# A change to a kernel

A Trainium2 kernel in raw Bass. Each change is traced through the code before it is run; then its result is given, and at the end why.

## The inputs

From the reference program:

~~~python
kernel_name = 'mk_gps_d2_gnn_r16_2d9c27'
~~~

The reference program's inputs, by name, type and shape:

~~~text
x: float32 [625, 1024]
src: int32 [20625]
dst: int32 [20625]
edge_type_8: int32 [20625]
L0_gnn_weight: float32 [8, 1024, 1024]
L0_gnn_root: float32 [1024, 1024]
L0_gnn_bias: float32 [1024]
L0_gnn_w_gate: float32 [2048, 1024]
L0_gnn_b_gate: float32 [1024]
L0_mix_W_qkv: float32 [3072, 1024]
L0_mix_b_qkv: float32 [3072]
L0_mix_W_proj: float32 [1024, 1024]
L0_mix_b_proj: float32 [1024]
L0_mix_proj_mat: float32 [64, 64]
L0_ffn_ln_g: float32 [1024]
L0_ffn_ln_b: float32 [1024]
L0_ffn_w1: float32 [256, 1024]
L0_ffn_w2: float32 [1024, 256]
L1_gnn_W: float32 [1024, 1024]
L1_gnn_b: float32 [1024]
L1_mix_Wq: float32 [1024, 1024]
L1_mix_bq: float32 [1024]
L1_mix_Wk: float32 [1024, 1024]
L1_mix_bk: float32 [1024]
L1_mix_Wv: float32 [1024, 1024]
L1_mix_bv: float32 [1024]
L1_mix_Wo: float32 [1024, 1024]
L1_mix_bo: float32 [1024]
L1_mix_P: float32 [64, 64]
L1_ffn_Wg_s: float32 [128, 1024]
L1_ffn_Wu_s: float32 [128, 1024]
L1_ffn_Wd_s: float32 [1024, 128]
L1_ffn_Wg: float32 [8, 128, 1024]
L1_ffn_Wu: float32 [8, 128, 1024]
L1_ffn_Wd: float32 [8, 1024, 128]
L1_ffn_Wr: float32 [8, 1024]
L1_ffn_rb: float32 [8]
~~~

## The kernel

This version passes the check below. Parts that the changes do not touch are left out, as marked.

~~~python
import itertools
import numpy as np
import concourse.bass as bass
from concourse import mybir
from concourse.alu_op_type import AluOpType as ALU
F32 = mybir.dt.float32
F32R = mybir.dt.float32r
F16 = mybir.dt.float16
BF16 = mybir.dt.bfloat16
I32 = mybir.dt.int32
I16 = mybir.dt.int16
U16 = mybir.dt.uint16
ACT = mybir.ActivationFunctionType
AX = mybir.AxisListType
NODES, D = 625, 1024
P, T = 125, 5
KT = D // 128
REL = 8
EDGES, EC = 20625, 165
NBUCKET = REL * T
GROUP = 256
NGROUP = (EDGES + NBUCKET * (GROUP - 1)) // GROUP
# ... lines 23 to 27 left out
NP2 = 626
C1, C2 = 500, 125
# ... lines 30 to 39 left out
NSL = 8
B_PRE0, B_PROJ0, B_PRE1, B_PROJ1, NBIAS = 0, 10, 12, 20, 22
def build(nc, a, out):
    PE, DVE, ALE, POOL, SP = nc.tensor, nc.vector, nc.scalar, nc.gpsimd, nc.sync
    sems = {}
    def S(name):
        if name not in sems:
            sems[name] = nc.alloc_semaphore(name)
        return sems[name]
# ... lines 49 to 54 left out
    def at(name, shape, dt, offset):
        return nc.alloc_sbuf_tensor_at(name, shape, dt, offset=offset)
# ... lines 57 to 61 left out
    R_RING = region(T * 2048)
    R_EXTRA = region(20480)
# ... lines 64 to 74 left out
    ring = at("ring", [P, T, 512], F32, R_RING)
    ps = nc.alloc_psum_tensor("ps", [128, 8, 512], F32)
# ... lines 77 to 83 left out
    ident = const("ident", [128, 128], F32)
# ... lines 85 to 90 left out
    R_EARLY = cpl[0]
# ... lines 92 to 95 left out
    def small(name, shape, dt):
        o = spl[0]
        n = int(np.prod(shape[1:])) * mybir.dt.size(dt)
        spl[0] += n + (-n) % 32
        assert spl[0] <= R_SMALL + 2560, name
        return at(name, shape, dt, o)
# ... lines 102 to 111 left out
    rgam = small("rgam", [128, 2], F32)
    qcur = small("qcur", [128, 1], I32)
    qcand = small("qcand", [128, 1], I32)
    q_rank, q_cand, q_took, q_top, q_part = (
        small(n, [128, 1], F32) for n in ("q_rank", "q_cand", "q_took", "q_top", "q_part"))
    qs = small("qs", [128, 1], F32)
    p_iota = small("p_iota", [128, 1], F32)
# ... lines 119 to 124 stand in the diff
    phase_no = [0]
    def meet():
        phase_no[0] += 1
# ... lines 128 to 140 left out
    def dma(dst, src, name, eng=None):
        (eng or ALE).dma_start(dst, src).then_inc(S(name), 16)
# ... lines 143 to 146 left out
    def wait(eng, *marks):
        for name, v in marks:
            eng.wait_ge(S(name), v)
    stream = a["stream"]
    def load_chunk(c, q, shift=0):
        SP.wait_ge(S("split_done"), c + 1)
        SP.dma_start(w_stage[:, q % NST, :],
                     stream[bass.ds(c + shift, 1)].rearrange("a p f -> p (a f)")).then_inc(S(f"landed{q % NST}"), 16)
    def load_block(c, q, base, s):
# ... lines 156 to 162 stand in the diff
            for q in range(NSL):
# ... lines 164 to 169 stand in the diff
    def load_x(eng, m):
        eng.dma_start(nat[:, m, :], a["x"][m * P:(m + 1) * P, :]).then_inc(S(f"ld_x{m}"), 16)
    ed_src, ed_dst, ed_typ = (at(n, [P, EC], I32, R_A + 50176 - (i + 1) * 672) for i, n in enumerate(("ed_src", "ed_dst", "ed_typ")))
    bd = at("a0_bd", [128, 128], F32, R_KV + 544)
    for m in range(3):
        load_x(SP, m)
# ... lines 176 to 178 left out
        load_chunk(c, c)
    for nm, dst in (("src", ed_src), ("dst", ed_dst), ("typ", ed_typ)):
        SP.dma_start(dst[:], a[nm].rearrange("(p c) -> p c", c=EC)).then_inc(S("ld_edges"), 16)
# ... lines 182 to 188 stand in the diff
    POOL.iota(p_iota_i[:], pattern=[[0, 1]], base=0, channel_multiplier=1)
    POOL.memset(ident[:], 0.0)
    POOL.memset(ones[:], 1.0)
    POOL.memset(zero[:], 0.0)
    POOL.drain()
    POOL.affine_select(out=ident[:], in_=ident[:], compare_op=ALU.not_equal, fill=1.0, base=0,
                       pattern=[[-1, 128]], channel_multiplier=1)
    POOL.affine_select(out=ltri[:], in_=ones[:], compare_op=ALU.is_gt, fill=0.0, base=0,
                       pattern=[[1, 128]], channel_multiplier=-1)
    POOL.drain().then_inc(S("consts"), 1)
    POOL.sem_inc(S("split_done"), NST)
    POOL.wait_ge(S("ld_x2"), 16)
    for m in (3, 4):
        load_x(POOL, m)
    def split_chunk(c, q, turn):
        POOL.wait_ge(S(f"landed{q % NST}"), 16 * turn)
        POOL.wait_ge(S("w_used"), c + 1)
        POOL.tensor_tensor(w_hi[:, q, :], w_stage[:, q % NST, :], zero[:].to_broadcast([128, 512]),
                           ALU.add).then_inc(S("hi_done"), 1)
        POOL.wait_ge(S("hi_done"), c + 1)
# ... lines 209 to 216 left out
    def split_low(c, q):
        POOL.wait_ge(S("hi_done"), c + 1)
        POOL.tensor_tensor(w_lo[:, q, :], w_stage[:, q % NST, :], w_hi[:, q, :].bitcast(F32),
# ... lines 220 to 229 stand in the diff
        split_chunk(c, c % NSL, c // NST + 1)
    split_rounds(C_BACK + (-C_BACK) % NSL, C_PROJ + KT)
    POOL.wait_ge(S("feed_full"), KT)
    for g in range(2):
        POOL.dma_start(z[:, :, g * 512:(g + 1) * 512], pre[2 + g].rearrange("t p f -> p t f")).then_inc(S("ld_z"), 16)
    for c in range(C_PROJ + KT, C_L1):
        split_low(c, c % NSL)
    POOL.wait_ge(S("split_done"), NST + C_L1 + NSL)
# ... lines 238 to 240 left out
    def split_act(c):
        ALE.wait_ge(S(f"landed{c % NST}"), 16 * (c // NST + 1))
        ALE.wait_ge(S("w_used"), c + 1)
        ALE.activation(w_hi[:, c % NSL, :], w_stage[:, c % NST, :], ACT.Copy).then_inc(S("hi_done"), 1)
# ... lines 245 to 248 left out
    PE.sem_inc(S("w_used"), NSL)
# ... lines 250 to 259 left out
    DVE.sem_inc(S("bank_free"), T)
# ... lines 261 to 279 left out
    def transpose_split(src, width, nk, hi, lo):
        free = []
        for k in range(nk):
# ... lines 283 to 285 left out
            for m in range(T):
                dst = ps[0:width, b, m * P:(m + 1) * P] if m < 4 else ps[0:width, b + 1, 0:P]
# ... lines 288 to 298 left out
        PE.matmul(dst, l_hi, r_hi, start=first, stop=False)
        PE.matmul(dst, l_hi, r_lo, start=False, stop=False)
        return PE.matmul(dst, l_lo, r_hi, start=False, stop=last)
    def dense_pe(g, c0, g0, extra_wait=None, between=None, freed=(1, 2, 3, 4, 5)):
        for k in range(KT):
            if extra_wait:
                extra_wait(k)
            PE.wait_ge(S("split_done"), NST + c0 + g * KT + k + 1)
            for m in range(T):
                if k == 0:
                    PE.wait_ge(S("bank_free"), (g + g0) * T + freed[m])
                last = three(ps[0:P, m, :], xt_hi[:, k, m * P:(m + 1) * P], xt_lo[:, k, m * P:(m + 1) * P],
                             w_hi[:, k, :], w_lo[:, k, :], k == 0, k == KT - 1)
                if m == T - 1:
                    last.then_inc(S("w_used"), 1)
                elif k == KT - 1:
                    last.then_inc(S("bank_full"), 1)
                if between:
                    between(k, m)
    def dense_pe_rows(g, c0, g0):
        for m in range(T):
            PE.wait_ge(S("bank_free"), (g + g0) * T + m + 1)
            for k in range(KT):
                if m == 0:
                    PE.wait_ge(S("split_done"), NST + c0 + g * KT + k + 1)
                last = three(ps[0:P, m, :], xt_hi[:, k, m * P:(m + 1) * P], xt_lo[:, k, m * P:(m + 1) * P],
                             w_hi[:, k, :], w_lo[:, k, :], k == 0, k == KT - 1)
                if m == T - 1:
                    last.then_inc(S("w_used"), 1)
# ... lines 328 to 330 left out
    EVEN = ((0, 314), (314, 312))
    def dense_turned(g, c0, g0, turned_before, between):
        for s in range(KT):
            b = s // 2
            PE.wait_ge(S("split_done"), NST + c0 + g * KT + s + 1)
            if s % 2 == 0:
                PE.wait_ge(S("bank_free"), (g + g0) * T + (5 if turned_before else 4) if b == 1 else
                           (g + g0) * T + (3 if turned_before else 2) if b == 0 else (g + g0 + 1) * T + b - 1)
            for kk in range(4):
                k = 4 * (s % 2) + kk
                f = slice(kk * 128, kk * 128 + 128)
                for h, (h0, hn) in enumerate(EVEN):
                    last = three(ps[:, 2 * (b % 2) + h, 0:hn], w_hi[:, s, f], w_lo[:, s, f], xt_hi[:, k, h0:h0 + hn],
                                 xt_lo[:, k, h0:h0 + hn], k == 0, k == KT - 1)
                    if kk == 3 and h == 1:
# ... lines 346 to 352 stand in the diff
            for m in rows:
                if k == 0:
                    PE.wait_ge(S("bank_free"), g0 * T + m + 1)
                last = three(ps[0:P, m, :], xt_hi[:, k, m * P:(m + 1) * P], xt_lo[:, k, m * P:(m + 1) * P],
                             w_hi[:, k, :], w_lo[:, k, :], k == 0, k == KT - 1)
                if m == T - 1:
                    last.then_inc(S("w_used"), 1)
# ... lines 360 to 362 left out
    def wait_bank(eng, g, m, c0, g0):
        if m < T - 1:
            eng.wait_ge(S("bank_full"), (g + g0) * (T - 1) + m + 1)
        else:
            eng.wait_ge(S("w_used"), NSL + c0 + (g + 1) * KT)
# ... lines 368 to 388 stand in the diff
    kv = at("a0_kv", [128, 130], F32, R_KV)
    DVE.memset(kv[:], 0.0)
# ... lines 391 to 480 left out
    for rows in ((0, 1), (2, 3, 4)):
        if rows[0]:
            PE.wait_ge(S("x_low"), T)
        for k in range(KT):
            PE.wait_ge(S("split_done"), NST + k + 1)
            for m in rows:
                if k == 0:
                    PE.wait_ge(S("bank_free"), m + 1)
                last = three(ps[0:P, m, :], xt_hi[:, k, m * P:(m + 1) * P], xt_lo[:, k, m * P:(m + 1) * P],
                             w_hi[:, k, :], w_lo[:, k, :], k == 0, k == KT - 1)
                if m == T - 1:
                    last.then_inc(S("w_used"), 1)
# ... lines 493 to 525 left out
    SC_GROUPS, HI_GROUPS = 2, 4
# ... lines 527 to 548 left out
    def bucket_counts(evacuate):
# ... lines 550 to 568 left out
        half = NBUCKET // 2
# ... lines 570 to 661 left out
    def scatter_act(c, j):
# ... lines 663 to 665 left out
        ALE.activation(sc_col[j][:], sc_lo[j][:], ACT.Copy, scale=e_col1[:, bass.ds(c, 1)]).then_inc(S("sc_scaled"), 1)
# ... lines 667 to 681 left out
    def hist_copy(g, gm):
# ... lines 683 to 685 left out
        ALE.activation(counts[gm][:, C1:NB], b1, ACT.Copy).then_inc(S("hi_rest"), 1)
        ALE.activation(counts[gm][:, 0:C1], b4, ACT.Copy).then_inc(S("hi_main"), 1)
    def hist_dve_add(g, gm, packed):
        bucket = nc.s_assert_within((packed >> (6 * gm)) & 63, 0, NBUCKET - 1,
                                    skip_runtime_bounds_check_because="a bucket's number is below NBUCKET")
# ... lines 691 to 701 left out
    def hist_pe(g, gm):
        hist_pe_rest(g - 1, (gm - 1) % 4)
        for j in range(2):
            q = 2 * gm + j
            PE.wait_ge(S("hi_dve"), g * 2 + j + 1)
            if j == 0:
# ... lines 708 to 714 stand in the diff
        mk = bucket_sums(mk)
        evacuate(1)
        split_low_dve(21, 24)
        mk = group_buckets(mk)
        dense(2)
        mk = pack_buckets(mk)
        positions(evacuate)
# ... lines 722 to 745 left out
        def scatter_step(i):
            def between(k, m):
                for j in range(sc_per):
                    if j * T // sc_per == m:
                        scatter_pe((i * KT + k) * sc_per + j, j)
            return between
        SC0, LEAD = 4, 6
# ... lines 753 to 768 left out
        for i in range(SC_GROUPS):
            for k in range(KT):
                for j in range(sc_per):
# ... lines 772 to 778 stand in the diff
        DVE.tensor_copy(slot[:, :, 0:NCHUNK], slot_ps.rearrange("p (a c) -> p a c", a=2))
        DVE.drain()
        DVE.sem_inc(S("hi_add"), 4)
# ... lines 782 to 784 left out
        HI0 = SC0 + SC_GROUPS
        assert HI0 + HI_GROUPS == G_PRE0
        per = NGROUP // HI_GROUPS
        assert per * HI_GROUPS == NGROUP and per * 4 == KT * T * 3
        def hist_of(h, s_):
# ... lines 790 to 795 stand in the diff
        first_of = [{first_step(h, k): k for k in range(KT)} for h in range(HI_GROUPS)]
        def hist_step(h):
            def between(k, m):
                n = hist_of(h, k * T + m)
                if n is not None:
                    hist_pe(h * per + n, (h * per + n) % 4)
            return between
# ... lines 803 to 808 left out
        for h in range(HI_GROUPS):
            if h < HI_GROUPS - 1:
                load_bias(h + HI0)
            else:
                r = B_PRE0 + G_PRE0 - 1
                ALE.dma_start(last_pre[:], a["bias"][r:r + 1, :].rearrange("(o g) f -> o g f", o=1).to_broadcast(
                    [P, T, 512])).then_inc(S("st_last"), 16)
            for n in range(per):
                if chunk_at(h, n):
                    split_act(chunk_at(h, n))
                hist_copy(h * per + n, (h * per + n) % 4)
        for n in range(2):
# ... lines 821 to 827 stand in the diff
                    hist_dve_hot(g + 2, (g + 2) % 4)
                if chunk_at(h, n):
# ... lines 830 to 833 left out
    dense_to_pre(G_PRE0, B_PRE0, beside)
    def last_evacuate(m):
# ... lines 836 to 838 left out
        DVE.tensor_tensor(last_pre[:, m, :], last_pre[:, m, :], ps[0:P, m, :], ALU.add).then_inc(S("bank_free"), 1)
# ... lines 840 to 843 left out
    qkf = at("a0_qkf", [P, 2, T, 128], F32, R_RING)
    qt = at("a0_qt", [128, 2, NODES], F32, R_RING + 5120)
    vx = at("a0_vx", [P, T, 130], F32, R_EARLY)
# ... lines 847 to 852 left out
    w1 = at("w1", [128, KT, FFN0], F32, R_EXTRA)
    w2 = at("w2", [128, FFN0 // 128, D], F32, R_EXTRA + 8192)
    bias_p = at("bias_proj0", [P, 2, 512], F32, R_EXTRA + 16384)
    lng = at("lng", [P, D], F32, R_EXTRA)
    lnb = at("lnb", [P, D], F32, R_EXTRA + D * 4)
    w1q = at("w1q", [128, KT, FFN0], BF16, R_RING)
    w2q = at("w2q", [128, FFN0 // 128, D], BF16, R_RING + 4096)
# ... lines 860 to 872 stand in the diff
    load_head(SP, 0, first=True)
    for m in range(T):
        SP.wait_ge(S("bank_free"), G_PRE0 * T + m + 1)
        SP.dma_start(pre[G_PRE0 - 1, m], last_pre[:, m, :]).then_inc(S("st_last"), 16)
    SP.wait_ge(S("st_last"), 16 + 16 * T)
    for g in range(2):
        SP.dma_start(nat[:, :, g * 512:(g + 1) * 512], pre[g].rearrange("t p f -> p t f")).then_inc(S(f"ld_u{g}"), 16)
# ... lines 880 to 882 left out
    def sp_late(c):
        if c == C_PROJ - 4:
            SP.wait_ge(S("a0_st"), 16 * (REL - 1))
            SP.wait_ge(S("c_sum"), REL)
            SP.dma_start(ao[:, :, 0:7 * 128], ao_dram[:, :, 0:7 * 128]).then_inc(S("ld_ao"), 16)
        if C_PROJ - 3 <= c < C_PROJ + 2:
            m = c - (C_PROJ - 3)
            SP.dma_start(x1[:, m, :], a["x"][m * P:(m + 1) * P, :]).then_inc(S("ld_res"), 16)
        if c == C_PROJ + 2:
            SP.wait_ge(S("mt_ready"), 1 + 16 * REL)
            SP.dma_start(w1[:], a["w1t"]).then_inc(S("ld_w"), 16)
        if c == C_PROJ + 3:
            SP.dma_start(w2[:], a["w2t"]).then_inc(S("ld_w"), 16)
# ... lines 896 to 898 left out
        if c == C_GATE + 4:
            SP.wait_ge(S("wq_done"), 2)
            SP.dma_start(lng[:], a["ln_g"].to_broadcast([P, D])).then_inc(S("ld_ln"), 16)
            SP.dma_start(lnb[:], a["ln_b"].to_broadcast([P, D])).then_inc(S("ld_ln"), 16)
# ... lines 903 to 922 left out
    c0, g0 = done["chunks"], done["groups"]
    many = PE.value_load(flag_i[0:1, 0:1], min_val=0, max_val=1)
    def feed_pe(src, k, n):
        if n >= 2:
            PE.wait_ge(S("feed_lo"), n - 1)
        for m in range(T):
            dst = ps[:, 5 + n % 2, m * P:(m + 1) * P] if m < 4 else ps[:, 7, 128 * (n % 2):128 * (n % 2) + P]
# ... lines 930 to 933 left out
    def feed_act(k, n):
        ALE.wait_ge(S("feed_full"), n + 1)
        ALE.activation(xt_hi[:, k, 0:C1], ps[:, 5 + n % 2, 0:C1], ACT.Copy)
        ALE.activation(xt_hi[:, k, C1:NODES], ps[:, 7, 128 * (n % 2):128 * (n % 2) + P], ACT.Copy).then_inc(S("feed_hi"), 1)
    def feed_dve(k, n):
        DVE.wait_ge(S("feed_hi"), n + 1)
        DVE.tensor_tensor(xt_lo[:, k, 0:C1], ps[:, 5 + n % 2, 0:C1], xt_hi[:, k, 0:C1].bitcast(F32), ALU.subtract)
        DVE.tensor_tensor(xt_lo[:, k, C1:NODES], ps[:, 7, 128 * (n % 2):128 * (n % 2) + P],
                          xt_hi[:, k, C1:NODES].bitcast(F32), ALU.subtract).then_inc(S("feed_lo"), 1)
    def ag_bank(i):
        return 5 + i % 3, *halves[i % 2]
    def counts_pe(r):
        PE.wait_ge(S("a_hi"), r + 1)
        for i in range(2):
            bank, h0, hn = ag_bank(i)
            PE.wait_ge(S("ag_free"), r * 18 + i + 1)
            def add(a16, t, first, last):
                return PE.matmul(ps[:, bank, 0:hn], ones16[0:P, :], a16[:, t, h0:h0 + hn], start=first, stop=last)
            for t in range(T - 1):
                add(a_hi, t, t == 0, False)
            with PE.If(many):
                PE.wait_ge(S("a_ready"), r + 1)
# ... lines 956 to 972 stand in the diff
                t_ = PE.matmul(dst, qt[:, i, m * P:(m + 1) * P], bd[:], start=True, stop=True)
        t_.then_inc(S("a0_B"), 1)
    def att_pe_c(r):
        PE.wait_ge(S("a0_E"), r + 1)
        for m in range(T):
            dst = ps[:, 5, m * P:(m + 1) * P] if m < 4 else ps[:, 6, 0:P]
            PE.transpose(dst, qkf[:, 0, m, :], ident[0:P, 0:P])
# ... lines 980 to 992 left out
    def relation_pe(r, more):
        PE.wait_ge(S("a0_Dd"), r + 1)
        for i in range(2, 18):
            bank, h0, hn = ag_bank(i)
            PE.wait_ge(S("ag_free"), r * 18 + i + 1)
            k = i // 2 - 1
            dst = ps[:, bank, 0:hn]
# ... lines 1000 to 1008 left out
                t_ = agg(xn_lo, a_hi, t, False, t == T - 1)
            t_.then_inc(S("ag_full"), 1)
# ... lines 1011 to 1018 stand in the diff
            if m == T - 1 and k == 3 and not more:
                PE.wait_ge(S("ld_ao"), 16)
# ... lines 1021 to 1023 left out
        dense_pe(r * 2, c0, g0, mean_ready, beside_first)
# ... lines 1025 to 1031 left out
    with PE.Fori(0, REL - 1) as r:
        relation_pe(r, True)
    with PE.Fori(REL - 1, REL) as r:
        relation_pe(r, False)
    def relation_act(r):
        for i in range(2, 18):
            h0, hn = halves[i % 2]
# ... lines 1039 to 1046 stand in the diff
        ALE.wait_ge(S("a0_C"), r + 1)
        ALE.activation(qft[:, 0:C1], ps[:, 5, 0:C1], ACT.Copy).then_inc(S("a0_Ca"), 1)
    xn32 = at("xn32", [P, T, D], F32, R_XN)
    def norm_again(m):
        ALE.activation(xn32[:, m, :], x1[:, m, :], ACT.Identity, scale=r_first[:, m:m + 1], bias=m_first[:, m:m + 1])
        ALE.activation(x1[:, m, :], x1[:, m, :], ACT.Identity, scale=r_first1[:, m:m + 1],
                       bias=m_first[:, m:m + 1]).then_inc(S("x_again"), 1)
    with ALE.Fori(0, REL - 1) as r:
        relation_act(r)
        ALE.wait_ge(S("a0_Dd"), r + 2)
        ALE.dma_start(ao_dram[:, :, bass.ds(r * 128, 128)], qkf[:, 0]).then_inc(S("a0_st"), 16)
# ... lines 1058 to 1071 left out
    def counts_dve(r):
        for i in range(2):
            bank, h0, hn = ag_bank(i)
            DVE.wait_ge(S("ag_full"), r * 18 + i + 2)
            DVE.tensor_scalar(rcnt[:, h0:h0 + hn], ps[:, bank, 0:hn], 1.0, None, ALU.max).then_inc(S("ag_free"), 1)
# ... lines 1077 to 1086 stand in the diff
        DVE.tensor_reduce(mx[:, :, 8:10], ps[0:P, 7, 0:256].rearrange("p (i t f) -> p i t f", i=2, f=64), AX.X, ALU.max)
        DVE.drain()
        for i in range(2):
            DVE.tensor_tensor(qkf[:, i, 0:4, :].rearrange("p t (s f) -> p (t s) f", s=2),
                              ps[0:P, 5 + i, :].rearrange("p (t f) -> p t f", f=64),
                              mx[:, i, 0:8].unsqueeze(2).to_broadcast([P, 8, 64]), ALU.subtract)
        DVE.tensor_tensor(qkf[:, :, 4, :].rearrange("p i (s f) -> p i s f", s=2),
                          ps[0:P, 7, 0:256].rearrange("p (i s f) -> p i s f", i=2, f=64),
                          mx[:, :, 8:10].unsqueeze(3).to_broadcast([P, 2, 2, 64]), ALU.subtract).then_inc(S("a0_Bd"), 1)
# ... lines 1096 to 1117 left out
    def relation_dve(r, more, early=None):
        DVE.wait_ge(S("rcnt"), r + 1)
        def low(j):
            h0, hn = halves[j % 2]
            DVE.wait_ge(S("mt_hi"), r * 16 + j + 1)
            DVE.tensor_tensor(xt_lo[:, j // 2, h0:h0 + hn], mtmp[j % 4][:, 0:hn],
                              xt_hi[:, j // 2, h0:h0 + hn].bitcast(F32), ALU.subtract).then_inc(S("mt_ready"), 1)
        for j in range(16):
            i = j + 2
            bank, h0, hn = ag_bank(i)
# ... lines 1128 to 1139 left out
        if more:
# ... lines 1141 to 1143 left out
            DVE.tensor_tensor(o, o, adj[:, bass.ds(r * T * NB, T * NB)], ALU.add).then_inc(S("c_sum"), 1)
# ... lines 1145 to 1147 left out
        for gg in range(2):
# ... lines 1149 to 1157 left out
            for m in range(T):
                wait_bank(DVE, r * 2 + gg, m, c0, g0)
                u_ = nat[:, m, gg * 512:(gg + 1) * 512]
                DVE.wait_ge(S("bank_free"), (r * 2 + g0) * T + T)
                DVE.tensor_tensor(u_, u_, ps[0:P, m, :], ALU.add).then_inc(S("bank_free"), 1)
# ... lines 1163 to 1174 left out
    c0, g0 = done["chunks"], done["groups"]
# ... lines 1176 to 1184 left out
    dense_pe(0, c0, g0, lambda k: PE.wait_ge(S("feed_lo"), k + 1), proj_first)
# ... lines 1186 to 1193 left out
    MAGIC = 1.5 * 2.0 ** 23
# ... lines 1195 to 1198 left out
    for i, w in enumerate((w1, w2)):
        wf = w[:].rearrange("p k f -> p (k f)")
        ALE.activation(wf, wf, ACT.Copy, scale=rgam[:, i:i + 1], bias=MAGIC).then_inc(S("w_round"), 1)
    for i, (w, wq) in enumerate(((w1, w1q), (w2, w2q))):
        ALE.wait_ge(S("w_clip"), i + 1)
        ALE.activation(wq[:].rearrange("p k f -> p (k f)"), w[:].rearrange("p k f -> p (k f)"), ACT.Copy,
                       bias=-MAGIC).then_inc(S("wq_done"), 1)
# ... lines 1206 to 1229 left out
        DVE.tensor_tensor(o, o, ps[0:P, m, :], ALU.add).then_inc(S("bank_free"), 1)
# ... lines 1231 to 1264 left out
        DVE.tensor_tensor(z[:, m, c], nat[:, m, c], ps[0:P, m, :], ALU.mult).then_inc(S("bank_free"), 1)
# ... lines 1266 to 1337 left out
    ROUNDS = 5
    RANKED = (D, FFN0)
    def find_rank(h, width, rank, beside=None):
# ... lines 1341 to 1343 left out
        first = RANKED.index(width) * (ROUNDS + 1)
# ... lines 1345 to 1450 left out
        def count_dve(name, i, keys, beside=None):
# ... lines 1452 to 1513 left out
    def quant_product(h, hq, width, hqt, product):
        nk = width // 128
        back = {}
        def front(m):
# ... lines 1518 to 1521 left out
            wait(PE, sig(ALE.activation(hq[:, m, :], h[:, m, :], ACT.Copy, bias=-MAGIC), "act_step"))
# ... lines 1523 to 1564 left out
    def round_gl(m):
# ... lines 1566 to 1569 left out
        ALE.activation(glq[:, m, :], gl[:, m, :], ACT.Copy, bias=-MAGIC).then_inc(S("gl_done"), 1)
    def turn_gl(m):
# ... lines 1572 to 1578 left out
        ALE.activation(glt[:, :, m * P:(m + 1) * P],
                       ps16[:, 6 + m % 2, 0:FFN0].rearrange("p (k n) -> p k n", k=FFN0 // 128)[:, :, 0:P],
                       ACT.Copy).then_inc(S("gl_copied"), 1)
# ... lines 1582 to 1655 left out
    ct_hi = at("ct_hi", [P, T, NP2], F32R, R_EXTRA + 2048)
    ct_lo = [at(f"ct_lo{k}", [P, NP2], F32R, R_A + 2 * T * D * 4 + k * 2560 if k < 3 else R_EXTRA + 2048 + 12544 + (k - 3) * 2528)
             for k in range(T)]
    c_nat = at("c_nat", [P, T, NODES], F32, R_NAT)
    h_nat = [at(f"h_nat{h}", [P, T, 512], F32, R_XN + h * 10240) for h in range(2)]
    hp_lo = [at(f"hp_lo{h}", [P, T, 512], F32R, R_XN + h * 10240) for h in range(2)]
    hp_hi = [at(f"hp_hi{h}", [P, T, 512], F32R, R_NAT + h * 10240) for h in range(2)]
# ... lines 1663 to 1669 stand in the diff
    qf_early = at("a1_qf0", [128, NP2], F32, R_XN + 12800)
    vx_even = at("a1_vx0", [P, T, 130], F32, R_XN + 15328)
    qt_late_even = at("a1_qt2", [128, 2, NP2], F32, R_NAT + 10240)
    vx_late_even = at("a1_vx2", [P, T, 130], F32, R_NAT + 15360)
    qt_late_odd = at("a1_qt3", [128, 2, NP2], F32, R_RING)
# ... lines 1675 to 1681 stand in the diff
        return (qt_late_odd if h % 2 else qt_late_even) if h >= HALF else qt_odd if h % 2 else qt_even
    def vx_of(h):
        return vx_odd if h % 2 else vx_late_even if h >= HALF else vx_even
# ... lines 1685 to 1688 left out
    c0, g0 = done["chunks"], done["groups"]
# ... lines 1690 to 1699 left out
    def stored1(n):
        for m in range(T):
            SP.wait_ge(S(f"stl1_{m}"), 16 * n + 16)
    def load_qk(h):
        if h <= HALF:
            for m in ((h % HALF,) if h % HALF < 3 else (3, 4)):
                SP.wait_ge(S(f"stl1_{m}"), 16 * (3 if h < HALF else 5) + 16)
        else:
            stored1(6)
        if h >= 2:
            SP.wait_ge(S("a1_B"), h - 1)
        for i in range(2):
            SP.dma_start(qt_of(h)[:, i, 0:NODES], pre_t[2 * i + h // HALF, h % HALF]).then_inc(S(f"a1_qk{h % 2}"), 16)
    def load_v(h):
        stored1(1 if h < HALF else 6)
        if h >= 2:
            SP.wait_ge(S("a1_C"), h - 1)
# ... lines 1717 to 1731 left out
    for m in range(T):
        ALE.sem_inc(S(f"stl1_{m}"), 16)
    def load_bias1(g):
        ALE.wait_ge(S("bank_free"), (g + g0) * T + T)
# ... lines 1736 to 1745 stand in the diff
    down_var(1)
    tile_norm(0, AGAIN)
    tile_norm(1, AGAIN)
# ... lines 1749 to 1771 left out
    def att1_pe(s):
        if s in B_STEP:
            h = B_STEP.index(s)
            qt = qt_of(h)
            PE.wait_ge(S(f"a1_qk{h % 2}"), h // 2 * 32 + 32)
            if h == HALF:
                for m in range(T):
                    PE.wait_ge(S(f"stl1_{m}"), 16 * 6 + 16)
# ... lines 1780 to 1784 left out
            for m in range(T):
                dst = ps[0:P, 5, m * 128:(m + 1) * 128] if m < 4 else ps[0:P, 7, 384:512]
# ... lines 1787 to 1804 left out
    def ct_pe(k):
        PE.wait_ge(S("ct_done"), k + 1)
        for t in range(T):
            dst = ps[0:P, 5, t * P:(t + 1) * P] if t < 4 else ps[0:P, 6, 0:P]
            t_ = PE.transpose(dst, c_nat[:, t, k * P:(k + 1) * P], ident[0:P, 0:P])
        t_.then_inc(S("ct_full"), 1)
    def beside_step(g, s):
        if g == 1 and s < T:
            ct_pe(s)
        att1_pe(g * KT + s)
    def beside_pre1(g):
        def between(k, m):
            if m == T - 1:
                beside_step(g, k)
        return between
    def agg1_pe(n):
# ... lines 1821 to 1823 left out
        PE.wait_ge(S("bank_free"), (h + G_AGG) * T + m + 1)
# ... lines 1825 to 1842 left out
    for rows in ((0, 1), (2, 3), (4,)):
        PE.wait_ge(S("x_low"), AGAIN + rows[-1] + 1)
        PE.wait_ge(S("down_free"), 6 if rows[0] == 0 else 2 * T)
# ... lines 1846 to 1852 stand in the diff
        agg1_pe(n)
        att1_pe(S_AGG + n)
# ... lines 1855 to 1858 left out
    dense_pe(0, C_P1, G_P1, lambda k: PE.wait_ge(S("feed_lo"), FEED1 + k + 1), beside_proj1)
# ... lines 1860 to 1863 left out
    dense_part(C_P1 + KT, G_P1 + 1, (2, 3, 4), beside_last)
    def store1(g):
# ... lines 1866 to 1875 stand in the diff
        if h == 1:
            ALE.wait_ge(S("a1_C"), HEADS2 - 1)
        for m in range(T):
            ALE.wait_ge(S("bank_free"), (6 + h + g0 + 1) * T + m + 1)
            ALE.activation(hp_hi[h][:, m, :], h_nat[h][:, m, :], ACT.Copy, scale=dis[:, m:m + 1]).then_inc(S("hp_hi"), 1)
# ... lines 1881 to 1894 left out
    def evac_pre1(g):
        DVE.wait_ge(S("ld_bl1"), 16 * NATURAL1.index(g) + 16)
        if g - 1 in TURNED1:
            for m in range(T):
                DVE.wait_ge(S(f"stl1_{m}"), 16 * g + 16)
        for m in range(T):
            wait_bank(DVE, g, m, c0, g0)
            if g < 6:
                DVE.wait_ge(S(f"stl1_{m}"), 16 * g + 16)
                o = ring[:, m, :]
            else:
                o = h_nat[g - 6][:, m, :]
# ... lines 1907 to 1925 stand in the diff
                                      ALU.mult, ALU.subtract)
        if m == T - 1:
            t_.then_inc(S("hp_ready"), 1)
    def att1_dve(s):
        if s in B_STEP:
            h = B_STEP.index(s)
# ... lines 1932 to 1962 left out
    def agg1_dve(n):
# ... lines 1964 to 1969 left out
        DVE.scalar_tensor_tensor(o, ps[0:P, m, :], dis[:, m:m + 1], o, ALU.mult, ALU.add).then_inc(S("bank_free"), 1)
# ... lines 1971 to 2021 left out
    def proj1_evac(g, m):
        wait_bank(DVE, g, m, C_P1, G_P1)
        o = x1[:, m, g * 512:(g + 1) * 512]
        DVE.tensor_tensor(o, o, ps[0:P, m, :], ALU.add).then_inc(S("bank_free"), 1)
# ... lines 2026 to 2052 left out
    H_ROUTER = ((0, 314, 4), (314, 312, 7))
    def router_pe(i):
        h0, hn, bank = H_ROUTER[i]
# ... lines 2056 to 2059 left out
    def router_copy(i):
        h0, hn, bank = H_ROUTER[i]
        DVE.wait_ge(S("router"), i + 1)
        DVE.tensor_copy(lgt[:, h0:h0 + hn], ps[0:NEXP, bank, 0:hn]).then_inc(S("logits"), 1)
# ... lines 2064 to 2087 left out
    c0, g0 = done["chunks"], done["groups"]
# ... lines 2089 to 2135 left out
    for g in range(G_UP + 1):
# ... lines 2137 to 2152 left out
        for m in range(T):
            s_ = sil[n_sil % 4]
# ... lines 2155 to 2182 left out
    c0, g0 = done["chunks"], done["groups"]
# ... lines 2184 to 2204 left out
    for h in range(2):
        for m in range(T):
# ... lines 2207 to 2211 left out
            for f, (b, e) in enumerate(cols):
# ... lines 2213 to 2215 left out
                eng = (ALE, SP)[n_part[0] % 2]
# ... lines 2217 to 2220 left out
                DVE.sem_inc(S("bank_free"), 1)
    for eng in (ALE, SP):
        eng.wait_ge(S("st_out"), 16 * n_part[0])
def kernel(**inputs):
# ... lines 2225 to 2236 left out
    stream = np.concatenate(
# ... lines 2238 to 2242 left out
    bias = np.concatenate([v[n] for n in ("L0_gnn_bias", "L0_gnn_b_gate", "L0_mix_b_qkv", "L0_mix_b_proj", "L1_gnn_b",
# ... lines 2244 to 2260 left out
~~~

## The check

Each version is built for the chip and then run in the instruction-level simulator with its race detector on. The run must end, and the outputs must be finite and agree with the reference within bounds. A version can fail by a data race, a semaphore race, a deadlock, NaN or inf, wrong values, a read of memory that it has not written, or a refusal by the build. The simulator fills memory that was never written with NaN and refuses most reads of bytes that still belong to an earlier tile.

## Change 1, to the kernel above

~~~diff
--- before.py
+++ after.py
@@ -119,6 +119,7 @@
     p_iota_i = small("p_iota_i", [128, 1], I32)
     qrs = small("qrs", [128, 1], F32)
     pre = nc.dram_tensor("pre", [G_PRE0, T, P, 512], F32, kind="Internal").ap()
+    pre_t0 = nc.dram_tensor("pre_t0", [4, 4, 128, NODES], F32, kind="Internal").ap()
     pre_t = nc.dram_tensor("pre_t", [4, 4, 128, NODES], F32, kind="Internal").ap()
     ao_dram = nc.dram_tensor("ao_dram", [P, T, D], F32, kind="Internal").ap()
     lanes = {"pe": PE, "dve": DVE, "act": ALE}
@@ -156,7 +157,7 @@
         b = s // 2
         SP.wait_ge(S("split_done"), c + 1)
         SP.dma_start(w_stage[:, q % NST, :].rearrange("p (k f) -> p k f", k=4),
-                     stream[base + 4 * (s % 2):base + 4 * (s % 2) + 4, :, b * 128:(b + 1) * 128].rearrange(
+                     stream[bass.ds(base + 4 * (s % 2), 4), :, b * 128:(b + 1) * 128].rearrange(
                          "k p f -> p k f")).then_inc(S(f"landed{q % NST}"), 16)
     def load_rounds(first, last, shift=0):
         with SP.Fori(first // NSL, last // NSL) as i:
@@ -164,6 +165,7 @@
                 load_chunk(i * NSL + q, q, shift)
     nloop = NSTREAM // NSL
     AHEAD = NST + NSL - 2
+    TURNED0 = (4, 5, 6, 7)
     C_REL, C_PROJ, C_GATE, C_L1 = 80, 208, 224, 240
     L1_ORDER = (6, 2, 4, 3, 5, 7, 0, 1)
     TURNED1 = (1, 2, 3, 4)
@@ -182,7 +184,11 @@
     SP.wait_ge(S("bd_zero"), 1)
     for i in range(2):
         SP.dma_start(bd[64 * i:64 * i + 64, 64 * i:64 * i + 64], a["pm0"]).then_inc(S("ld_bd"), 16)
-    load_rounds(NSL, C_REL)
+    load_rounds(NSL, TURNED0[0] * KT)
+    with SP.Fori(TURNED0[0], TURNED0[-1] + 1) as i:
+        for s in range(KT):
+            load_block(i * NSL + s, s, i * NSL, s)
+    load_rounds((TURNED0[-1] + 1) * KT, C_REL)
     for c in range(C_REL, C_REL + AHEAD):
         load_chunk(c, c % NSL, KT * G_PROJ)
     POOL.iota(iota_i[:], pattern=[[1, NP2]], base=0, channel_multiplier=0)
@@ -220,10 +226,16 @@
                            ALU.subtract).then_inc(S("split_done"), 1)
     for c in range(NSL):
         split_low(c, c)
+    ring_t = at("ring_t", [128, 4, NP2], F32, R_RING)
+    PIECES = [(0, slice(0, NODES)), (1, slice(0, NODES)), (2, slice(0, NODES)), (3, slice(0, 314)), (3, slice(314, NODES))]
     for g in range(G_PRE0 - 1):
         for m in range(T):
             POOL.wait_ge(S("bank_free"), (g + 1) * T + m + 1)
-            POOL.dma_start(pre[g, m], ring[:, m, :]).then_inc(S(f"stpre0_{m}"), 16)
+            if g in TURNED0:
+                b, c = PIECES[m]
+                POOL.dma_start(pre_t0[g - TURNED0[0], b][:, c], ring_t[:, b, c]).then_inc(S(f"stpre0_{m}"), 16)
+            else:
+                POOL.dma_start(pre[g, m], ring[:, m, :]).then_inc(S(f"stpre0_{m}"), 16)
     POOL.wait_ge(S("split_done"), NST + C_BACK)
     POOL.wait_ge(S("rcnt"), 1)
     for c in range(C_BACK, C_BACK + (-C_BACK) % NSL):
@@ -346,7 +358,19 @@
                         last.then_inc(S("w_used"), 1)
                     elif k == KT - 1:
                         last.then_inc(S("bank_full"), 1)
-            between(s)
+                    if between and 2 * kk + h in (0, 2, 4, 5, 7):
+                        between(s, (0, 2, 4, 5, 7).index(2 * kk + h))
+    bias_t = small("bias_t", [128, 4, 4], F32)
+    def pieces_of(b):
+        return (b,) if b < 3 else (3, 4)
+    def turned_evac(b, bias, factor, stored, count):
+        for m in pieces_of(b):
+            DVE.wait_ge(S(f"{stored}_{m}"), count)
+            for h, (h0, hn) in enumerate(EVEN):
+                if b < 3 or m == 3 + h:
+                    hn = min(hn, NODES - h0)
+                    t_ = DVE.tensor_scalar(ring_t[:, b, h0:h0 + hn], ps[:, 2 * (b % 2) + h, 0:hn], bias, factor, ALU.add, ALU.mult)
+            t_.then_inc(S("bank_free"), 1)
     def dense_part(c0, g0, rows, behind):
         for k in range(KT):
             PE.wait_ge(S("split_done"), NST + c0 + k + 1)
@@ -368,21 +392,40 @@
     def dense_to_pre(groups, bias0, side):
         c0, g0 = done["chunks"], done["groups"]
         tag = f"pre{g0}"
-        bias_t = at("bias_" + tag, [P, 512], F32, R_EXTRA)
+        bias_p = at("bias_" + tag, [P, 512], F32, R_EXTRA)
         def load_bias(g):
-            ALE.wait_ge(S("bank_free"), (g + g0) * T + T)
-            ALE.dma_start(bias_t[:], a["bias"][bass.ds(g + bias0, 1), :].to_broadcast([P, 512])).then_inc(S("b" + tag), 16)
+            if g == TURNED0[0]:
+                ALE.dma_start(bias_t[:].rearrange("p g b -> p (g b)"), a["bias"][bias0 + g:bias0 + g + 4, :].rearrange(
+                    "g (b f) -> f (g b)", f=128), allow_slow_non_contiguous=True).then_inc(S("ld_bt"), 16)
+            elif g not in TURNED0:
+                ALE.wait_ge(S("bank_free"), (g - len(TURNED0) * (g - 1 in TURNED0)) * T + T)
+                ALE.dma_start(bias_p[:], a["bias"][bass.ds(g + bias0, 1), :].to_broadcast([P, 512])).then_inc(S("b" + tag), 16)
         def stored(g):
             for m in range(T):
                 ALE.wait_ge(S(f"st{tag}_{m}"), 16 * g + 16)
         def evacuate(g):
-            DVE.wait_ge(S("b" + tag), 16 * g + 16)
+            DVE.wait_ge(S("b" + tag), 16 * (g - sum(t < g for t in TURNED0)) + 16)
+            if g - 1 in TURNED0:
+                for m in range(T):
+                    DVE.wait_ge(S(f"st{tag}_{m}"), 16 * g)
             for m in range(T):
                 wait_bank(DVE, g, m, c0, g0)
                 if g:
                     DVE.wait_ge(S(f"st{tag}_{m}"), 16 * g)
-                DVE.tensor_tensor(ring[:, m, :], ps[0:P, m, :], bias_t[:], ALU.add).then_inc(S("bank_free"), 1)
-        side(lambda g, between=None: dense_pe(g, c0, g0, between=between), evacuate, load_bias)
+                DVE.tensor_tensor(ring[:, m, :], ps[0:P, m, :], bias_p[:], ALU.add).then_inc(S("bank_free"), 1)
+        def evacuate_block(g, b):
+            if g == TURNED0[0]:
+                DVE.wait_ge(S("ld_bt"), 16)
+                DVE.wait_ge(S(f"st{tag}_{b}"), 16 * g)
+                DVE.wait_ge(S(f"st{tag}_{b + 1}"), 16 * g)
+            DVE.wait_ge(S("w_used"), NSL + c0 + g * KT + 2 * b + 2)
+            turned_evac(b, bias_t[:, g - TURNED0[0], b:b + 1], 1.0, "st" + tag, 16 * g)
+        def dense(g, between=None):
+            if g in TURNED0:
+                dense_turned(g, c0, g0, g - 1 in TURNED0, between)
+            else:
+                dense_pe(g, c0, g0, between=between, freed=(3, 3, 4, 5, 5) if g - 1 in TURNED0 else (1, 2, 3, 4, 5))
+        side(dense, evacuate, evacuate_block, load_bias)
         stored(groups - 2)
         done["chunks"] += groups * KT
         done["groups"] += groups
@@ -708,7 +751,7 @@
                 PE.wait_ge(S("hi_main"), g + 1)
             PE.matmul(group_banks(gm)[0], hot_row[q][:, 0:P], hot_col[q][:, 0:C1], start=(j == 0), stop=(j == 1),
                       skip_group_check=True)
-    def beside(dense, evacuate, load_bias):
+    def beside(dense, evacuate, evacuate_block, load_bias):
         mk = bucket_counts(evacuate)
         split_low_dve(16, 21)
         dense(1)
@@ -772,7 +815,9 @@
                     scatter_dve((i * KT + k) * sc_per + j, j)
                     if j == 4:
                         split_dve(C_HAND + LEAD + i * KT + k)
-            evacuate(i + SC0)
+                if k % 2 == 0 and (i, k) != (0, 0):
+                    evacuate_block(SC0 + i if k else SC0 + i - 1, k // 2 - 1 if k else 3)
+        evacuate_block(SC0 + SC_GROUPS - 1, 3)
         PE.matmul(slot_ps, zero16, hot_col[5][0:P, 0:2 * NCHUNK], start=False, stop=True).then_inc(S("sc_pe"), 1)
         wait(DVE, mk_zero)
         DVE.wait_ge(S("sc_pe"), sc_per + ECP + 1)
@@ -790,6 +835,8 @@
             gap = 4 if h < HI_GROUPS - 1 else 8
             n = s_ - s_ // gap
             return n if s_ % gap != gap - 1 and n < per else None
+        def slot_of(h, n):
+            return [s_ for s_ in range(KT * T) if hist_of(h, s_) == n][0]
         def first_step(h, k):
             steps = [hist_of(h, s_) for s_ in (k * T, k * T + 1) if hist_of(h, s_) is not None]
             return steps[0] if steps else per - 1
@@ -821,7 +868,11 @@
             hist_dve_hot(n, n)
         for h in range(HI_GROUPS):
             for n in range(per):
-                if n == per - 1 and h < HI_GROUPS - 1:
+                if h + HI0 in TURNED0:
+                    for b in range(4):
+                        if n == min([i for i in range(per) if slot_of(h, i) >= (2 * b + 2) * T] + [per - 1]):
+                            evacuate_block(h + HI0, b)
+                elif n == per - 1 and h < HI_GROUPS - 1:
                     evacuate(h + HI0)
                 g = h * per + n
                 if g + 2 < NGROUP:
@@ -860,13 +911,15 @@
     gsum = small("gsum", [128, 2], F32)
     att_scale = 64.0 ** -0.25
     def load_head(eng, h, first=False):
-        for i, dst in enumerate((qkf[:, 0], qkf[:, 1], vx[:, :, 0:128])):
-            if first:
-                part = pre[4 + 2 * i, :, :, 0:128].rearrange("t p f -> p t f")
-            else:
-                half = nc.s_assert_within(h >> 2, 0, 1, skip_runtime_bounds_check_because="there are eight head pairs")
-                part = pre[bass.ds(half + 4 + 2 * i, 1), :, :, bass.ds((h & 3) * 128, 128)].rearrange("a t p f -> p (a t) f")
-            eng.dma_start(dst, part).then_inc(S("a0_ld"), 16)
+        half = 0 if first else nc.s_assert_within(h >> 2, 0, 1, skip_runtime_bounds_check_because="there are eight head pairs")
+        for i in range(2):
+            part = pre_t0[2 * i, 0] if first else pre_t0[bass.ds(half + 2 * i, 1), bass.ds(h & 3, 1)].rearrange("a b p n -> p (a b n)")
+            eng.dma_start(qt[:, i, :], part).then_inc(S("a0_ld"), 16)
+        if first:
+            part = pre[8, :, :, 0:128].rearrange("t p f -> p t f")
+        else:
+            part = pre[bass.ds(half + 8, 1), :, :, bass.ds((h & 3) * 128, 128)].rearrange("a t p f -> p (a t) f")
+        eng.dma_start(vx[:, :, 0:128], part).then_inc(S("a0_ld"), 16)
     SP.wait_ge(S("a_hi"), 1)
     for m in range(T):
         SP.wait_ge(S(f"stpre0_{m}"), 16 * (G_PRE0 - 2) + 16)
@@ -956,17 +1009,9 @@
                 for t in range(T):
                     add(a_lo, t, False, False)
             add(a_hi, T - 1, False, True).then_inc(S("ag_full"), 1)
-    def att_pe_a(r):
+    def att_pe_b(r):
         PE.wait_ge(S("a0_ld"), r * 48 + 48)
         PE.wait_ge(S("ag_free"), r * 18 + 21)
-        for i in range(2):
-            for m in range(T):
-                dst = ps[:, 5 + i, m * P:(m + 1) * P] if m < 4 else ps[:, 7, 128 * i:128 * i + P]
-                t_ = PE.transpose(dst, qkf[:, i, m, :], ident[0:P, 0:P])
-        t_.then_inc(S("a0_A"), 1)
-    def att_pe_b(r):
-        PE.wait_ge(S("a0_Ad"), r + 1)
-        PE.wait_ge(S("a0_Aa"), r + 1)
         for i in range(2):
             for m in range(T):
                 dst = ps[0:P, 5 + i, m * 128:(m + 1) * 128] if m < 4 else ps[0:P, 7, i * 128:(i + 1) * 128]
@@ -1011,8 +1056,8 @@
         def mean_ready(k):
             PE.wait_ge(S("mt_ready"), 1 + r * 16 + 2 * k + 2)
         def beside_first(k, m):
-            if m == T - 1 and k in (1, 4, 6):
-                {1: att_pe_a, 4: att_pe_b, 6: att_pe_c}[k](r)
+            if m == T - 1 and k in (2, 5):
+                {2: att_pe_b, 5: att_pe_c}[k](r)
         def beside_second(k, m):
             if m == T - 1 and k == 2:
                 att_pe_d(r, more)
@@ -1039,8 +1084,6 @@
             j = i - 2
             ALE.wait_ge(S("ag_scaled"), r * 16 + j + 1)
             ALE.activation(xt_hi[:, j // 2, h0:h0 + hn], mtmp[j % 4][:, 0:hn], ACT.Copy).then_inc(S("mt_hi"), 1)
-        ALE.wait_ge(S("a0_A"), r + 1)
-        ALE.activation(qt[:, 1, 0:C1], ps[:, 6, 0:C1], ACT.Copy).then_inc(S("a0_Aa"), 1)
         ALE.wait_ge(S("a0_Bd"), r + 1)
         fview = qkf[:].rearrange("p i t f -> p (i t) f")
         ALE.activation(fview, fview, ACT.Exp, scale=att_scale, bias=eps_t[:]).then_inc(S("a0_E"), 1)
@@ -1077,10 +1120,6 @@
         DVE.wait_ge(S("ag_free"), 3 + r * 18 + 2)
         DVE.reciprocal(rcnt[:, 0:NODES], rcnt[:, 0:NODES]).then_inc(S("rcnt"), 1)
     def att_dve_front(r):
-        DVE.wait_ge(S("a0_A"), r + 1)
-        DVE.tensor_copy(qt[:, 0, 0:C1], ps[:, 5, 0:C1])
-        DVE.tensor_copy(qt[:, :, C1:NODES],
-                        ps[:, 7, 0:256].rearrange("p (i n) -> p i n", i=2)[:, :, 0:P]).then_inc(S("a0_Ad"), 1)
         DVE.wait_ge(S("a0_B"), r + 1)
         for i in range(2):
             DVE.tensor_reduce(mx[:, i, 0:8], ps[0:P, 5 + i, :].rearrange("p (t f) -> p t f", f=64), AX.X, ALU.max)
@@ -1663,7 +1702,6 @@
     ao1 = at("ao1", [P, T, D], F32, R_A)
     bias_l1 = at("bias_l1", [P, 512], F32, R_EXTRA)
     bias_o = at("bias_o", [P, 2, 512], F32, R_NAT + 12544)
-    ring_t = at("ring_t", [128, 4, NP2], F32, R_RING)
     qt_even = at("a1_qt0", [128, 2, NP2], F32, R_XN)
     qt_odd = at("a1_qt1", [128, 2, NP2], F32, R_XN + 5120)
     kf_early = at("a1_kf0", [P, T, 128], F32, R_XN + 10240)
@@ -1675,7 +1713,6 @@
     kf_late = at("a1_kf1", [P, T, 128], F32, R_RING + 5024)
     qf_late = at("a1_qf1", [128, NP2], F32, R_RING + 7616)
     vx_odd = vx
-    bias_t = small("bias_t", [128, 4, 4], F32)
     HALF = HEADS2 // 2
     a1_scale = 64.0 ** -0.25
     def qt_of(h):
@@ -1736,10 +1773,8 @@
         r = B_PRE1 + L1_ORDER[g]
         ALE.dma_start(bias_l1[:], a["bias"][r:r + 1, :].to_broadcast([P, 512])).then_inc(S("ld_bl1"), 16)
     load_bias1(0)
-    for i in range(4):
-        r = B_PRE1 + 2 + i
-        ALE.dma_start(bias_t[:, i, :], a["bias"][r, :].rearrange("(b f) -> f b", f=128),
-                      allow_slow_non_contiguous=True).then_inc(S("ld_bt"), 16)
+    ALE.dma_start(bias_t[:].rearrange("p g b -> p (g b)"), a["bias"][B_PRE1 + 2:B_PRE1 + 6, :].rearrange(
+        "g (b f) -> f (g b)", f=128), allow_slow_non_contiguous=True).then_inc(S("ld_bt"), 16)
     down_add(0)
     down_var(0)
     down_add(1)
@@ -1846,7 +1881,7 @@
         dense_part(c0, g0, rows, beside_again(rows))
     for g in range(1, G_PRE1):
         if g in TURNED1:
-            dense_turned(g, c0, g0, g - 1 in TURNED1, lambda s: beside_step(g, s))
+            dense_turned(g, c0, g0, g - 1 in TURNED1, beside_pre1(g))
         else:
             dense_pe(g, c0, g0, between=beside_pre1(g), freed=(3, 3, 4, 5, 5) if g - 1 in TURNED1 else (1, 2, 3, 4, 5))
     for n in range(2 * T):
@@ -1866,10 +1901,9 @@
         for m in range(T):
             ALE.wait_ge(S("bank_free"), (g + g0 + 1) * T + m + 1)
             ALE.dma_start(pre[L1_ORDER[g], m], ring[:, m, :]).then_inc(S(f"stl1_{m}"), 16)
-    def pieces_of(b):
-        return ((b, slice(0, NODES)),) if b < 3 else ((3, slice(0, 314)), (4, slice(314, NODES)))
     def store_turned(g, b):
-        for m, c in pieces_of(b):
+        for m in pieces_of(b):
+            c = PIECES[m][1]
             ALE.wait_ge(S("bank_free"), (g + g0 + 1) * T + m + 1)
             ALE.dma_start(pre_t[L1_ORDER[g] - 2, b][:, c], ring_t[:, b, c]).then_inc(S(f"stl1_{m}"), 16)
     def hp_act(h):
@@ -1907,19 +1941,12 @@
             DVE.tensor_tensor(o, ps[0:P, m, :], bias_l1[:], ALU.add).then_inc(S("bank_free"), 1)
     def evac_turned(g, b):
         if (g, b) == (1, 0):
-            DVE.wait_ge(S("ld_bt"), 64)
+            DVE.wait_ge(S("ld_bt"), 32)
         if g - 1 not in TURNED1:
             for m in (b, b + 1):
                 DVE.wait_ge(S(f"stl1_{m}"), 16 * g + 16)
         DVE.wait_ge(S("w_used"), NSL + c0 + g * KT + 2 * b + 2)
-        bias = bias_t[:, L1_ORDER[g] - 2, b:b + 1]
-        for m, c in pieces_of(b):
-            DVE.wait_ge(S(f"stl1_{m}"), 16 * g + 16)
-            for h, (h0, hn) in enumerate(EVEN):
-                if b < 3 or m == 3 + h:
-                    hn = min(hn, NODES - h0)
-                    t_ = DVE.tensor_scalar(ring_t[:, b, h0:h0 + hn], ps[:, 2 * (b % 2) + h, 0:hn], bias, a1_scale, ALU.add, ALU.mult)
-            t_.then_inc(S("bank_free"), 1)
+        turned_evac(b, bias_t[:, L1_ORDER[g] - 2, b:b + 1], a1_scale, "stl1", 16 * g + 16)
     def hp_dve(h, m):
         DVE.wait_ge(S("hp_hi"), h * T + m + 1)
         t_ = DVE.scalar_tensor_tensor(hp_lo[h][:, m, :], h_nat[h][:, m, :], dis[:, m:m + 1], hp_hi[h][:, m, :].bitcast(F32),
~~~

### Trace

1. Hunks in order.
 - DRAM `pre_t0` [4,4,128,625] is added.
 - `load_block` indexes with `bass.ds`. `TURNED0 = (4,5,6,7)`. The SP load loop is split in three.
 - `ring_t` moves up, `PIECES` is new, and POOL stores pieces for the turned groups.
 - `dense_turned` calls `between(s, m)` five times per s. `bias_t`, `pieces_of` and `turned_evac` become shared.
 - `dense_to_pre` gets `bias_p`, `evacuate_block` and new counts.
 - `beside` places block evacuations in the scatter and histogram loops.
 - `load_head` fills `qt` directly. Stage A and semaphores `a0_A`, `a0_Ad`, `a0_Aa` go.
 - Layer 1 reuses the helpers, and its `ld_bt` wait becomes 32.

2. SP loads. `load_rounds(8, 32)` gives i = 1..3, the turned loop gives i = 4..7, and `load_rounds(64, 80)` gives i = 8, 9. Chunks 8..79 are therefore each loaded once. For i = 4, s = 0, base 32 reads stream 32..35, columns 0:128. For s = 7 it reads 36..39, columns 384:512. The last trip reaches row 63. `dense_turned` uses `k = 4 * (s % 2) + kk` with block `b = s // 2`, the same layout. A register in `split_done` waits and in `bass.ds` already appears in `load_chunk`.

3. Do the semaphore counts of a turned group match a natural one? `w_used` gets one increment per s, so 8. `bank_full` gets one at k = 7, h = 0 per b, so 4 = T-1. `turned_evac` increments `bank_free` once for b = 0, 1, 2 and twice for b = 3, so 5. All three agree with the formulas for groups 8 and 9.

4. PSUM reuse. Group 4 (natural before it): b = 0 waits 22, which is rows 0, 1 freed; b = 1 waits 24, rows 2, 3; b = 2 waits 26, block 0 evacuated; b = 3 waits 27. Group 5: b = 0 waits 28, block 2 of group 4 freeing banks 0, 1; b = 1 waits 30, both parts of block 3. Group 8 uses `(3, 3, 4, 5, 5)`: banks 0, 1 after block 2, bank 2 after piece 3, bank 3 after piece 4. The DVE reads banks `2*(b%2)+h` after `w_used` has covered s = 2b+1, while PE is in the other pair. No bank is shared.

5. Ring overlap. `ring_t` block b covers bytes 2504b to 2504b+2500, and ring row m covers 2048m upward. Block 0 touches rows 0, 1; block 1 rows 1, 2; block 2 rows 2, 3; block 3 rows 3, 4. At g = 4 the waits on `_{b}` and `_{b + 1}` at 64 cover exactly those rows, stored for groups 0..3. Between turned groups, piece m waits 16g. Group 8 waits for all five at 128 before its first row. The top is 10016 of 10240 bytes. POOL's store waits `(g + 1) * T + m + 1`, matching piece order.

6. Bias. Loads on the natural semaphore are groups 0, 1, 2, 3, 8. `evacuate(8)` waits 16*(8-4)+16 = 80, which is five loads. `load_bias(8)` waits (8-4)*5+5 = 25, meaning group 3, the last reader of `bias_p`, is evacuated. `bias_t` takes rows 4..7 of the block in one DMA, where (g b) has uniform step 128 because a row is 512. Layer 0 waits 16. In layer 1 the second DMA brings 32, and it is issued behind `load_bias1(0)`, whose `bank_free` wait follows the layer 0 readers. The layer 0 call `load_bias(4)` is in left-out lines.

7. Can the scatter loop deadlock? The DVE does scatter for k = 0, 1, 2, then block 0, which waits for s = 1; PE needs only scatter data of k ≤ 1 for that. PE's s = 4 needs block 0, already issued. Block 1 after k = 4 needs s = 3, block 2 after k = 6 needs s = 5, and block 3 after (1, 0) needs s = 7, whose scatter operands for k = 7 came earlier. Group 5 needs block 3 only at s = 2. The final `evacuate_block(5, 3)` follows all scatter work. No cycle.

8. Histogram loop. NGROUP = 120 and per = 30; for gap 4, `slot_of(n) = n + n // 3`. Block 0 lands at n = 8 (slot 10), block 1 at n = 15 (slot 20), block 2 at n = 23 (slot 30), block 3 at n = 29. Before n = 15 the DVE may need add 14, whose rest product comes in `hist_pe(15)` at slot 20. That slot is s = 4, m = 0, after block 0's release at n = 8. Block 1 is needed at slot 30, and n = 15 precedes it. At n = 29 the wait is for s = 7; PE's last call at slot 38 needs hot rows made at n = 27. The next group's slot 0 needs only block 2. No cycle.

9. `between` points (0, 2, 4, 5, 7) yield m = 0..4. Layer 1's `beside_pre1` acts only at m = 4, after the `w_used` increment, as the old `between(s)` did.

10. Attention. q is groups 4, 5 and k is 6, 7; `pre_t0[2*i + half, h & 3]` picks the 128 features of a head pair, already feature-major, as the removed transposes produced. `qt` ends at 10120 of the ring. Three DMAs still give 48. The first load waits `stpre0_m` at 144, after all ring stores. The size-1 grouping "(a b n)" has the form of `load_chunk`'s "(a f)".

11. Which orders went with stage A? `att_pe_b` now carries `a0_ld` and `ag_free` itself. DVE writes `qkf` after `a0_B`. Among the earlier readers are the `ao_dram` store from `qkf[:, 0]` and the previous head's products. The load of the next head formerly wrote `qkf`, so it had to follow that store. Its wait is in left-out, unchanged lines, and a chain load → `a0_ld` → PE → `a0_B` carries it to the DVE. `qt`'s only printed reader is `att_pe_b`, earlier in the same chain. B at k = 2 and C at k = 5 wait on `mt_ready` and on stages that precede them.

12. Operand coverage. `EVEN` reaches column 625 of `xt_hi` and `xt_lo`. The printed layer 0 writers of x reach NODES only; the relation phase runs later. Does an initial memset exist? The setup lines are left out, so this stays undecided. `turned_evac` clips hn to 311, so a pad value would stay in an unread PSUM column, though the matmul would still read it.

13. Weighing: every printed count, slot and cycle closes. The riskiest new access is the turned block overwriting natural rows in the ring, closed by the pair of waits in `evacuate_block` at g = 4. The pad column is the one residual risk, possibly an unwritten read. The forecast is a pass.

Verdict before the run: it passes the check (chance of passing: 70 in 100).

### Result

The version passed the check.

## Why change 1 passed

A near version deadlocked:

~~~text
DeadlockException: Deadlock detected!
simulate(): machine quiescent with 52 timeline(s) still parked — deadlock:
  core 0 I-19271: parked on SemWait { wait: SyncWait { sync_type: semaphore, id: 103, ant_name: Some("split_done"), wait_mode: sem_ge_reg, wait_value: None, wait_reg: Some("SP_tmp_219") }, receive_overhead_ns: 0 }
  core 0 I-2377: parked on SemWait { wait: SyncWait { sync_type: semaphore, id: 137, ant_name: Some("sc_scaled"), wait_mode: sem_ge_imm, wait_value: Some(89), wait_reg: None }, receive_overhead_ns: 29 }
~~~

From that version to this one:

~~~diff
--- before.py
+++ after.py
@@ -395,9 +395,9 @@
         bias_p = at("bias_" + tag, [P, 512], F32, R_EXTRA)
         def load_bias(g):
-            ALE.wait_ge(S("bank_free"), (g + g0) * T + T)
             if g == TURNED0[0]:
                 ALE.dma_start(bias_t[:].rearrange("p g b -> p (g b)"), a["bias"][bias0 + g:bias0 + g + 4, :].rearrange(
                     "g (b f) -> f (g b)", f=128), allow_slow_non_contiguous=True).then_inc(S("ld_bt"), 16)
             elif g not in TURNED0:
+                ALE.wait_ge(S("bank_free"), (g - len(TURNED0) * (g - 1 in TURNED0)) * T + T)
                 ALE.dma_start(bias_p[:], a["bias"][bass.ds(g + bias0, 1), :].to_broadcast([P, 512])).then_inc(S("b" + tag), 16)
         def stored(g):
~~~

The easiest place to break was the ScalarE queue between groups 4 and 5. `turned_evac` raises `bank_free` to 30 only at block 3 of group 4. The DVE reaches that block through `evacuate_block(SC0 + i if k else SC0 + i - 1, k // 2 - 1 if k else 3)` at i = 1, k = 0, after that step's scatters. Beside those scatters stands `split_dve`, which needs `hi_done`, raised by `split_act` on ScalarE; the message does not name the engine that waits for `sc_scaled`.

In the near version every `load_bias(g)` began with a `bank_free` wait of 5g + 5, so 30 for g = 5. If ScalarE makes that call before the second scatter group (the call is left out), the circle closes: ScalarE waits for block 3, and the DVE waits for the next `hi_done`. The message shows a wait for `sc_scaled` at 89. That fits 88 = 8 × 11 columns for the first group, if `sc_per` is 11, a value not printed. The `split_done` wait parked on an SP register is likely a consequence. The ScalarE wait is not named in the message.

The passing version puts the wait inside `elif g not in TURNED0:`. Groups 5, 6 and 7 then wait for nothing and need no load, since one DMA fills `bias_t`. Group 8 waits 25, the release of `bias_p` by group 3. The deciding rule comes from the code: an in-order queue must not wait for an evacuation that its own later work feeds.

On a chip. No chip run of this version is shown, and a pass in the simulator leaves that open.

The trace in hindsight. The forecast was right, but the trace closed the riskiest circle only in part. Step 7 says "No cycle" after following PE and DVE alone. ScalarE, which raises `sc_scaled`, was not followed, and a wait for that semaphore is among those on which the near version stopped. Step 6 recounted 80 and 25 correctly but did not remark that groups 5 to 7 now carry no wait. Recounted without error: waits 22, 24, 26, 27, 28 and 30; ring bytes; slots 10, 20, 30 and 38; 144; 10120. Step 11 rested partly on left-out lines, and step 12 left the pad column open. The pass settles both for the simulator only.

To carry over. When an evacuation is moved later, into a loop that interleaves it with other work, list every engine that waits on its semaphore, bias loads included. Check that none of them must first feed the evacuating engine by later work, behind that wait in its own queue.
